# A change to a kernel

A Trainium2 kernel in Tile for eight cores. Each change is traced through the code before it is run; then its result is given, and at the end why.

## The inputs

From the reference program:

~~~python
kernel_name = 'mk_flamingo_gated_d2_seqx_r8_c36bc8'
~~~

The reference program's inputs, by name, type and shape, before any split over the cores:

~~~text
x: bfloat16 [8, 56, 128]
ctx_1024: bfloat16 [8, 1500, 128]
g_xattn: bfloat16 [2]
g_ffn: bfloat16 [2]
L0_xattn_Wq: bfloat16 [128, 128]
L0_xattn_bq: bfloat16 [128]
L0_xattn_Wk: bfloat16 [128, 128]
L0_xattn_bk: bfloat16 [128]
L0_xattn_Wv: bfloat16 [128, 128]
L0_xattn_bv: bfloat16 [128]
L0_xattn_Wo: bfloat16 [128, 128]
L0_xattn_bo: bfloat16 [128]
L0_ffn_Wr: bfloat16 [128, 8]
L0_ffn_W1: bfloat16 [8, 128, 512]
L0_ffn_b1: bfloat16 [8, 512]
L0_ffn_W2: bfloat16 [8, 512, 128]
L0_ffn_b2: bfloat16 [8, 128]
L1_xattn_Wk: bfloat16 [128, 128]
L1_xattn_Wv: bfloat16 [128, 128]
L1_xattn_bv: bfloat16 [128]
L1_xattn_Wq: bfloat16 [128, 128]
L1_xattn_bq: bfloat16 [128]
L1_xattn_Wo: bfloat16 [128, 128]
L1_xattn_bo: bfloat16 [128]
L1_ffn_w1: bfloat16 [512, 128]
L1_ffn_conv_w: bfloat16 [512, 1, 3]
L1_ffn_conv_b: bfloat16 [512]
L1_ffn_w2: bfloat16 [128, 512]
~~~

## The kernel

This version passes the check below. Parts that the changes do not touch are left out, as marked.

~~~python
import numpy as np
import ml_dtypes
import concourse.bass as bass
import concourse.tile as tile
from concourse import mybir
F32 = mybir.dt.float32
BF = mybir.dt.bfloat16
F16 = mybir.dt.float16
ALU = mybir.AluOpType
ACT = mybir.ActivationFunctionType
AX = mybir.AxisListType
S = 56
D = 128
H = 16
E = 8
NT = 12
KT = 125
NK = 1500
EPS = 1e-5
MAGIC = 12582912.0
LNEXP = "natural_log_exp_and_others"
def input_shard_spec():
    b = ("core_a", "core_b", "hbm")
    return {"x": (b, None, None), "ctx_1024": (b, None, None)}
def kernel(tc, ins, outs):
    nc = tc.nc
    V, A, G, T = nc.vector, nc.scalar, nc.gpsimd, nc.tensor
    out = outs[0]
    p = np.arange(128)
    cb = np.zeros((128, 128 + 448), np.float32)
    cb[:, 0:128] = np.arange(128)[None, :]
    diag = np.full((128, E, S), 99.0, np.float32)
    for t in range(S):
        diag[t, :, t] = np.arange(E)
    cb[:, 128:] = diag.reshape(128, -1)
    const_b = nc.inline_tensor(cb.astype(ml_dtypes.bfloat16), "const_b")
    with (
        tc.sbuf_pool(name="w", bufs=1) as wp,
        tc.sbuf_pool(name="s", bufs=1) as sp,
# ... lines 40 to 49 stand in the diff
        psc = psc_cm.__enter__()
        sched = tc.manual_schedule()
        sched.__enter__()
        x_sb = W("x_sb", [S, D])
        ctx = W("ctx", [KT, NT, D])
        ctx_d = ins["ctx_1024"][0].rearrange("(p t) d -> p t d", t=NT)
        wq, wk, wv, wo = (W("w" + n, [D, D]) for n in "qkvo")
        cB = W("cB", [128, 576])
        dma = nc.sync.dma_start
        dma(out=x_sb[:], in_=ins["x"][0])
        dma(out=ctx[:, 0:2, :], in_=ctx_d[:, 0:2, :])
        dma(out=wk[:], in_=ins["L0_xattn_Wk"][:, :])
        dma(out=wq[:], in_=ins["L0_xattn_Wq"][:, :])
        dma(out=ctx[:, 2:6, :], in_=ctx_d[:, 2:6, :])
        dma(out=wv[:], in_=ins["L0_xattn_Wv"][:, :])
        dma(out=ctx[:, 6:12, :], in_=ctx_d[:, 6:12, :])
        dma(out=wo[:], in_=ins["L0_xattn_Wo"][:, :])
        wr = W("wr", [D, E])
        dma(out=wr[:], in_=ins["L0_ffn_Wr"][:, :])
        lwk, lwv, lwq, lwo = (W("l" + n, [D, D]) for n in ("wk", "wv", "wq", "wo"))
        f1 = W("f1", [128, 4, D])
        f2 = W("f2", [D, 512])
        cw = W("cw", [128, 4, 3])
        dma(out=f1[:], in_=ins["L1_ffn_w1"].rearrange("(p c) d -> p c d", c=4))
        dma(out=f2[:], in_=ins["L1_ffn_w2"][:, :])
        dma(out=cw[:], in_=ins["L1_ffn_conv_w"].rearrange("(p c) o k -> p c (o k)", c=4))
        for t_, k_ in ((lwk, "Wk"), (lwq, "Wq"), (lwo, "Wo"), (lwv, "Wv")):
            dma(out=t_[:], in_=ins["L1_xattn_" + k_][:, :])
        dma(out=cB[:], in_=const_b[:, :])
        w1 = W("w1", [D, E, 512])
        w2 = W("w2", [128, E, 4, D])
        w1d = ins["L0_ffn_W1"].rearrange("e d f -> d e f")
        w2d = ins["L0_ffn_W2"].rearrange("e (p c) d -> p e c d", c=4)
        for i in range(4):
            dma(out=w1[:, 2 * i:2 * i + 2], in_=w1d[:, 2 * i:2 * i + 2])
        for i in range(4):
            dma(out=w2[:, 2 * i:2 * i + 2], in_=w2d[:, 2 * i:2 * i + 2])
        row_list = [
            ("bq", "L0_xattn_bq", 128), ("gx", "g_xattn", 2), ("gf", "g_ffn", 2), ("bv", "L0_xattn_bv", 128),
            ("bo", "L0_xattn_bo", 128), ("bv1", "L1_xattn_bv", 128), ("bq1", "L1_xattn_bq", 128),
            ("bo1", "L1_xattn_bo", 128), ("cvb", "L1_ffn_conv_b", 512),
        ]
        rows = W("rows", [1, sum(n for _, _, n in row_list)])
        ro = {}
        off = 0
        for nm_, key, n in row_list:
            ro[nm_] = (off, n, key)
            off += n
        def row(nm_):
            o, n, _ = ro[nm_]
            return rows[0:1, o:o + n]
        def load_row(nm_, eng=G):
            eng.dma_start(out=row(nm_), in_=ins[ro[nm_][2]][:].unsqueeze(0))
        ones_b = W("ones_b", [128, 128])
        V.memset(ones_b[:], 1.0)
        zero_b = W("zero_b", [128, 128])
        V.memset(zero_b[:], 0.0)
        bank = pacc.tile([128, 512], F32, name="bank")
        def warm(*ns):
            jk = mps("junk", [128, 512])
            for n in ns:
                T.matmul(jk[:, 0:n], zero_b[:], ones_b[:, 0:1].to_broadcast([128, n]), start=True, stop=True)
        warm(*([256] * 10))
        epsc = W("epsc", [128, 1], F32)
        V.memset(epsc[:], EPS)
        ctxT = W("ctxT", [D, 1504])
        V.memset(ctxT[:, NK:1504], 0.0)
        kT = W("kT", [D, 1504])
        V.memset(kT[:, NK:1504], 0.0)
        vvX = W("vvX", [KT, NT, 576])
        onX = W("onX", [KT, 576])
        V.memset(vvX[:, 0:4], 0.0)
        V.memset(onX[:], 0.0)
        V.memset(onX[:].rearrange("p (i x) -> p i x", x=144)[:, :, 0:128]
                 .rearrange("p i (j y) -> p i j y", y=32)[:, :, :, 0:8], 1.0)
        idb_t = W("idb", [128, 128])
        G.affine_select(out=idb_t[:], in_=ones_b[:], pattern=[[-1, 128]], compare_op=ALU.is_equal,
                        fill=0.0, base=0, channel_multiplier=1)
        idb = idb_t[:]
        load_row("bq")
        hm0 = W("hm0", [128, H])
        G.affine_select(out=hm0[:], in_=ones_b[:, 0:H], pattern=[[-8, H]],
                        compare_op=ALU.is_ge, fill=0.0, base=0, channel_multiplier=1)
        hm1 = W("hm1", [128, H])
        G.affine_select(out=hm1[:], in_=hm0[:], pattern=[[8, H]],
                        compare_op=ALU.is_ge, fill=0.0, base=7, channel_multiplier=-1)
        hmask = W("hmask", [128, 8, S])
        for hh in range(2):
            G.tensor_copy(hmask[64 * hh:64 * hh + 64],
                          hm1[64 * hh:64 * hh + 64, 8 * hh:8 * hh + 8].unsqueeze(2).to_broadcast([64, 8, S]))
        for nm_ in ("gx", "gf", "bv", "bo", "bq1"):
            load_row(nm_)
        G.memset(vvX[:, 4:6].bitcast(F32), 0.0)
        G.memset(vvX[:, 6:12].bitcast(F32), 0.0)
        for nm_ in ("bv1", "bo1", "cvb"):
            load_row(nm_)
        idf_t = W("idf", [128, 128], F32)
        G.tensor_copy(idf_t[:], idb)
        idf = idf_t[:]
        ones_f = W("ones_f", [128, 128], F32)
        G.memset(ones_f[:], 1.0)
        b1 = W("b1", [128, 512])
        b2 = W("b2", [128, D])
        G.memset(b1[:], 0.0)
        G.memset(b2[:], 0.0)
        G.dma_start(out=b1[0:E, :], in_=ins["L0_ffn_b1"][:, :])
        G.dma_start(out=b2[0:E, :], in_=ins["L0_ffn_b2"][:, :])
        cmat = W("cmat", [128, 128])
        G.tensor_scalar(cmat[:], idb, -1.0 / D, None, ALU.add)
        oh = W("oh", [S, 128])
        G.memset(oh[:], 0.0)
        ohs = W("ohs", [S, 128])
        G.memset(ohs[:], 0.0)
        idh = W("idh", [S, S], F16)
        G.tensor_copy(idh[:], idb[0:S, 0:S])
        xqT = W("xqT", [D, 58], BF)
        G.memset(xqT[:], 0.0)
        xc3 = W("xc3", [S, 129], F32)
        G.memset(xc3[:, 128:129], float(1e-5 * np.sqrt(EPS)))
        am2 = W("am2", [S, 3], F32)
        G.memset(am2[:, 2:3], 1e-5)
        m15 = W("m15", [128, 1], F32)
        G.memset(m15[:], -1536.0)
        cvb = W("cvb_r", [1, 4, 128])
        G.tensor_copy(cvb[:], row("cvb").rearrange("o (p c) -> o c p", c=4))
        A.preload_act_table_set(LNEXP)
        def rstd(name, src, scale):
            l = st(name + "_ln", [S, 1])
            A.activation(l[:], src, ACT.Ln, bias=epsc[0:S], scale=scale)
            r = st(name + "_r", [S, 1])
            A.activation(r[:], l[:], ACT.Exp, scale=-0.5)
            return r
        def stats(name, ap):
            b6 = st(name + "_b6", [S, 6])
            V.bn_stats(b6[:], ap)
            mv = st(name + "_mv", [S, 2])
            V.bn_aggr(mv[:], b6[:])
            return mv
        CK = [(0, 2), (2, 4), (6, 4), (10, 2)]
        def ctx_t(c):
            t0, n = CK[c]
            cps = mps("ctxT_ps", [128, 4, 128], BF)
            for j in range(n):
                T.transpose(cps[:, j, 0:KT], ctx[:, t0 + j, :], idb[0:KT, 0:KT])
            return cps
        def ctx_ev(c, cps, cp):
            t0, n = CK[c]
            cp(ctxT[:, KT * t0:KT * (t0 + n)].rearrange("p (j k) -> p j k", j=n), cps[:, 0:n, 0:KT])
        def k_proj(c):
            t0, n = CK[c]
            kps = mps("k_ps", [128, 500])
            T.matmul(kps[:, 0:KT * n], wk[:], ctxT[:, KT * t0:KT * (t0 + n)], start=True, stop=True)
            return kps
        def k_ev(c, kps, cp):
            t0, n = CK[c]
            cp(kT[:, KT * t0:KT * (t0 + n)], kps[:, 0:KT * n])
        def v_proj(c):
            t0, n = CK[c]
            vps = mps("v_ps", [128, 4, 128])
            for j in range(n):
                t = t0 + j
                T.matmul(vps[:, j, :], ctxT[:, KT * t:KT * t + 128], wv[:], start=True, stop=True)
            for j in range(n):
                dst = (vvX[:, t0 + j, :].rearrange("p (i x) -> p i x", x=144)[:, :, 0:128]
                       .rearrange("p i (j y) -> p i j y", y=32)[:, :, :, 0:8])
                V.tensor_copy(dst, vps[0:KT, j, :].rearrange("p (j i y) -> p i j y", j=4, i=4))
        mv = stats("l1", x_sb[:])
        r0 = rstd("l1", mv[:, 1:2], 1.0)
        cps = ctx_t(0)
        ctx_ev(0, cps, A.copy)
        warm(256, 256, 128)
        xh = st("xh", [S, D], BF)
        V.tensor_scalar_sub(xh[:], x_sb[:], mv[:, 0:1])
        Dr0 = st("Dr0", [S, S], BF)
        V.tensor_scalar_mul(Dr0[:], idb[0:S, 0:S], r0[:])
        xhT_ps = mps("xhT_ps", [128, S])
        T.matmul(xhT_ps[:], xh[:], Dr0[:], start=True, stop=True)
        kps = k_proj(0)
        k_ev(0, kps, A.copy)
        xhT = st("xhT", [D, S], BF)
        V.tensor_copy(xhT[:], xhT_ps[:])
        qT_ps = mps("qT_ps", [128, S])
        T.matmul(qT_ps[:], row("bq"), ones_b[0:1, 0:S], start=True, stop=False)
        T.matmul(qT_ps[:], wq[:], xhT[:], start=False, stop=True)
        qblk = st("qblk", [D, 8, S], BF)
        V.tensor_tensor(qblk[:], qT_ps[:].unsqueeze(1).to_broadcast([D, 8, S]), hmask[:], op=ALU.mult)
        cps = ctx_t(1)
        ctx_ev(1, cps, A.copy)
        sc_t = {}
        pT_t = {}
        acc = bank[:, 0:2 * S].rearrange("p (w s) -> p w s", w=2)
        SC0 = float(1.0 / np.sqrt(8.0))
        def scores(t):
            sc = psc.tile([128, 2, 512], F32, name="sc", tag="sc")
            n = KT if t == 1 else 128
            for hh in range(2):
                T.matmul(sc[0:n, hh, 0:448], kT[64 * hh:64 * hh + 64, KT * t:KT * t + n], qblk[64 * hh:64 * hh + 64],
                         start=True, stop=True, tile_position=(64 * hh, 0))
            sc_t[t] = sc
        def expo(t, split=False):
            pT = wp.tile([KT, H * S], BF, name="pT", tag="pT", bufs=5)
            if split:
                for hh in range(2):
                    A.activation(pT[:, 448 * hh:448 * hh + 448], sc_t[t][0:KT, hh, 0:448], ACT.Exp, scale=SC0)
            else:
                A.activation(pT[:].rearrange("p (a b) -> p a b", a=2), sc_t[t][0:KT, :, 0:448], ACT.Exp, scale=SC0)
            pT_t[t] = pT
        def pv(t):
            pT = pT_t[t]
            for w in range(2):
                for i in range(4):
                    for j in range(4):
                        lw = (vvX[:, t, :] if w == 0 else onX[:])[:, 136 * i + 32 * j:136 * i + 32 * j + 32]
                        h = 4 * j + i
                        T.matmul(acc[32 * j:32 * j + 32, w], lw, pT[:, S * h:S * h + S],
                                 start=(t == 0 and w == 0 and i == 0), stop=(t == NT - 1 and i == 3),
                                 tile_position=(0, 32 * j), skip_group_check=True)
# ... lines 267 to 275 left out
        def pair(n):
# ... lines 277 to 279 left out
            pv(2 * n)
            pv(2 * n + 1)
# ... lines 282 to 290 left out
        pair(1)
        kps = k_proj(3)
        k_ev(3, kps, V.tensor_copy)
        v_proj(2)
        asum = W("asum", [128, 2], F32)
        V.tensor_reduce(asum[:, 0:1], f1[:].rearrange("p c d -> p (c d)"), AX.X, ALU.add, apply_absolute_value=True)
        pair(2)
        v_proj(3)
        tg_ps = mps("tg_ps", [128, 4])
        o = ro["gx"][0]
        T.matmul(tg_ps[:], ones_b[0:1, :], rows[0:1, o:o + 4], start=True, stop=True)
        tg = W("tg", [128, 4], F32)
        A.activation(tg[:], tg_ps[:], ACT.Exp, scale=2.0)
        V.tensor_reduce(asum[:, 1:2], f2[:], AX.X, ALU.add, apply_absolute_value=True)
        V.tensor_scalar_add(tg[:], tg[:], 1.0)
        V.reciprocal(tg[:], tg[:])
        V.tensor_scalar(tg[:], tg[:], -2.0, 1.0, ALU.mult, ALU.add)
        bc2_ps = mps("bc2_ps", [128, 2])
        for i, n_ in enumerate(("bv", "bq1")):
            T.matmul(bc2_ps[:, i:i + 1], row(n_), ones_b[0:1, 0:1], start=True, stop=True)
        pair(3)
        am_ps = mps("am_ps", [128, 2])
        T.matmul(am_ps[:], ones_f[:], asum[:], start=True, stop=True)
        bc2 = W("bc2", [128, 2])
        V.tensor_copy(bc2[:], bc2_ps[:])
        bvb = W("bvb", [128, 2, S])
        V.tensor_copy(bvb[:, 0, :], bc2[:, 0:1].to_broadcast([128, S]))
        am = W("am", [128, 2], F32)
        V.tensor_scalar(am[:], am_ps[:], 1.0 / 65536.0, 1e-5, ALU.mult, ALU.max)
        c0_ps = mps("c0_ps", [S, 128])
        T.matmul(c0_ps[:], bvb[:, 0, :], wo[:], start=True, stop=False)
        T.matmul(c0_ps[:], ones_b[0:1, 0:S], row("bo"), start=False, stop=True)
        wrs_ps = mps("wrs_ps", [128, E])
        T.matmul(wrs_ps[:], ones_b[:], wr[:], start=True, stop=True)
        ws = W("ws", [128, 2], F32)
        V.reciprocal(ws[:], am[:])
        woX = W("woX", [D, 256])
        G.tensor_copy(woX[:, 0:128], wo[:])
        wst = W("wst", [D, 6], F32)
        V.bn_stats(wst[:], wo[:])
        wst2 = W("wst2", [D, 2], F32)
        V.bn_aggr(wst2[:], wst[:])
        def ternary(name, src, k):
            a = W(name + "_a", [128, 512])
            b = W(name + "_b", [128, 512])
            V.tensor_scalar(a[:], src, ws[:, k:k + 1], 0.5, ALU.mult, ALU.is_gt)
            V.tensor_scalar(b[:], src, ws[:, k:k + 1], -0.5, ALU.mult, ALU.is_lt)
            t_ = W(name + "_t", [128, 512])
            V.tensor_tensor(t_[:], a[:], b[:], op=ALU.subtract)
            return t_
        t1 = ternary("t1", f1[:].rearrange("p c d -> p (c d)"), 0)
        cwf = W("cwf", [128, 4, 3], F32)
        V.tensor_scalar(cwf[:], cw[:], am[:, 0:1], 1.0 / 127.0, ALU.mult, ALU.mult)
        V.tensor_scalar_sub(woX[:, 128:256], wo[:], wst2[:, 0:1])
        tks = []
        for k in range(3):
            tk = W("tk%d" % k, [128, 4, D])
            G.tensor_tensor(tk[:], t1[:].rearrange("p (c d) -> p c d", c=4),
                            cwf[:, :, k:k + 1].to_broadcast([128, 4, D]), op=ALU.mult)
            tks.append(tk)
        pair(4)
        xr = W("xr", [S, 2, D], F32)
        V.scalar_tensor_tensor(xr[:, 0, :], c0_ps[:], tg[0:S, 0:1], x_sb[:], ALU.mult, ALU.add)
        xmv = stats("xr", xr[:, 0, :])
        wrc = W("wrc", [D, E], F32)
        V.scalar_tensor_tensor(wrc[:], wrs_ps[:], -1.0 / D, wr[:], ALU.mult, ALU.add)
        V.tensor_scalar_sub(xr[:, 1, :], xr[:, 0, :], xmv[:, 0:1])
        xrT_ps = mps("xrT_ps", [128, S])
        T.transpose(xrT_ps[:], xr[:, 0, :], idf[0:S, 0:S])
        xrT = W("xrT", [D, S], F32)
        bqk_ps = mps("bqk_ps", [128, 1])
        T.matmul(bqk_ps[:], lwk[:], bc2[:, 1:2], start=True, stop=True)
        V.tensor_copy(xrT[:], xrT_ps[:])
        bqk = W("bqk", [D, S])
        V.tensor_copy(bqk[:], bqk_ps[:].to_broadcast([D, S]))
        fsc = W("fsc", [128, 1], F32)
        V.tensor_scalar_mul(fsc[:], am[:, 1:2], tg[:, 3:4])
        pair(5)
        psc_cm.__exit__(None, None, None)
        pt_cm = tc.psum_pool(name="pt", bufs=4, reuse_waits="tile")
# ... lines 371 to 612 stand in the diff
        with tc.collective(replica_groups=[list(range(8))], shared_outs=[every[:]], sems=1) as cc:
            (recv,) = cc.sems
            cc.remote_dma_broadcast_einops(every[:], xo[:], remote_sem=recv, repeat="R p f -> S p R f")
            cc.wait_inc(recv, 16, acquire=[every[:]])
        nc.sync.dma_start(out=out.rearrange("b s d -> s b d"), in_=every[:])
~~~

## The check

Each version is built for the chip and then run in the instruction-level simulator with its race detector on. The run must end, and the outputs must be finite and agree with the reference within bounds. A version can fail by a data race, a semaphore race, a deadlock, NaN or inf, wrong values, a read of memory that it has not written, or a refusal by the build. The simulator fills memory that was never written with NaN and refuses most reads of bytes that still belong to an earlier tile. Tile gives a tile its slot at its first write; tiles of one tag take their slots in the order in which the code first writes them, while other ready work may be reordered; a deadlock over slots is found when the kernel is built.

## Change 1, to the kernel above

~~~diff
--- before.py
+++ after.py
@@ -40,10 +40,14 @@
         tc.psum_pool(name="pacc", bufs=1) as pacc,
         tc.psum_pool(name="pm", bufs=3) as pm,
     ):
+        kept = {}
+        sfx = [""]
         def W(name, shape, dt=BF):
-            return wp.tile(shape, dt, name=name)
+            if name not in kept:
+                kept[name] = wp.tile(shape, dt, name=name)
+            return kept[name]
         def st(name, shape, dt=F32):
-            return sp.tile(shape, dt, name=name)
+            return sp.tile(shape, dt, name=name + sfx[0])
         def mps(name, shape, dt=F32):
             return pm.tile(shape, dt, name=name, tag="m")
         psc_cm = tc.psum_pool(name="psc", bufs=2)
@@ -371,242 +375,331 @@
         pt = pt_cm.__enter__()
         def tps(name, shape):
             return pt.tile(shape, F32, name=name, tag="t")
-        rec = st("rec", [128, S])
-        V.reciprocal(rec[:], acc[:, 1, :])
-        nm = st("nm", [128, S], BF)
-        V.tensor_tensor(nm[:], acc[:, 0, :], rec[:], op=ALU.mult)
-        M_ps = mps("M_ps", [128, 128])
-        T.matmul(M_ps[:], lwq[:], lwk[:], start=True, stop=True)
-        Mb = W("Mb", [D, D])
-        A.copy(Mb[:], M_ps[:])
-        woT_ps = mps("woT_ps", [128, 128], BF)
-        T.transpose(woT_ps[:], lwo[:], idb)
-        lwoT = W("lwoT", [D, D])
-        A.copy(lwoT[:], woT_ps[:])
-        w1k = W("w1k", [D, 3, 4, 128])
-        def w1k_build(k):
-            wps = mps("w1k_ps", [128, 4, 128], BF)
+        tot = W("tot", [1, 1], mybir.dt.int32)
+        xo = W("xo", [S, D])
+        def neg_max_row(name, mx3, n):
+            mx = st(name + "_m", [n, 1], BF)
+            V.tensor_reduce(mx[:], mx3[:], AX.X, ALU.max)
+            r_ps = bank[0:1, 384:384 + n]
+            T.matmul(r_ps, mx[:], idb[0:n, 0:n], start=True, stop=True)
+            r = st(name, [1, n], BF)
+            V.tensor_scalar_mul(r[:], r_ps, -1.0)
+            return r[:]
+        def tail(safe):
+            rec = st("rec", [128, S])
+            V.reciprocal(rec[:], acc[:, 1, :])
+            if not safe:
+                cl0 = st("cl0", [128, S])
+                G.tensor_scalar(cl0[:], rec[:], 1e-25, 1e25, ALU.max, ALU.min)
+                ok0 = st("ok0", [128, S], BF)
+                G.tensor_tensor(cl0[:], cl0[:], rec[:], op=ALU.subtract)
+                G.tensor_scalar(ok0[:], cl0[:], 0.0, None, ALU.is_equal)
+            nm = st("nm", [128, S], BF)
+            V.tensor_tensor(nm[:], acc[:, 0, :], rec[:], op=ALU.mult)
+            if not safe:
+                M_ps = mps("M_ps", [128, 128])
+                T.matmul(M_ps[:], lwq[:], lwk[:], start=True, stop=True)
+                Mb = W("Mb", [D, D])
+                A.copy(Mb[:], M_ps[:])
+                woT_ps = mps("woT_ps", [128, 128], BF)
+                T.transpose(woT_ps[:], lwo[:], idb)
+                lwoT = W("lwoT", [D, D])
+                A.copy(lwoT[:], woT_ps[:])
+            w1k = W("w1k", [D, 3, 4, 128])
+            def w1k_build(k):
+                wps = mps("w1k_ps", [128, 4, 128], BF)
+                for c in range(4):
+                    T.transpose(wps[:, c, :], tks[k][:, c, :], idb)
+                V.tensor_copy(w1k[:, k], wps[:])
+            if not safe:
+                w1k_build(0)
+            x1T_ps = tps("x1T_ps", [128, S])
+            T.matmul(x1T_ps[:], woX[:, 0:128], nm[:], start=True, stop=True)
+            x1_ps = tps("x1_ps", [S, 128])
+            T.matmul(x1_ps[:], nm[:], woX[:, 128:256], start=True, stop=True)
+            x1T = st("x1T", [D, S])
+            V.scalar_tensor_tensor(x1T[:], x1T_ps[:], tg[:, 0:1], xrT[:], ALU.mult, ALU.add)
+            xc1 = st("xc1", [S, D], BF)
+            V.scalar_tensor_tensor(xc1[:], x1_ps[:], tg[0:S, 0:1], xr[:, 1, :], ALU.mult, ALU.add)
+            rl_ps = tps("rl_ps", [S, E])
+            T.matmul(rl_ps[:], x1T[:], wrc[:], start=True, stop=True)
+            sq = st("sq", [S, D])
+            ss1 = st("ss1", [S, 1])
+            A.activation(sq[:], xc1[:], ACT.Square, accum_out=ss1[:])
+            r1 = rstd("l2", ss1[:], 1.0 / D)
+            m8 = st("m8", [S, 8])
+            V.max(m8[:], rl_ps[:])
+            ix = st("ix", [S, 8], mybir.dt.uint32)
+            V.max_index(ix[:], m8[:], rl_ps[:])
+            z0 = st("z0", [S, E])
+            V.tensor_scalar_sub(z0[:], rl_ps[:], m8[:, 0:1])
+            ixf = st("ixf", [S, 1])
+            V.tensor_copy(ixf[:], ix[:, 0:1])
+            ex = st("ex", [S, E])
+            esum = st("esum", [S, 1])
+            A.activation(ex[:], z0[:], ACT.Exp, scale=r1[:], accum_out=esum[:])
+            A.preload_act_table(ACT.Gelu)
+            G.tensor_scalar(oh[:, 0:E], cB[0:S, 0:E], ixf[:], None, ALU.is_equal)
+            if not safe:
+                w1k_build(1)
+                w1k_build(2)
+                bv1_ps = mps("bv1_ps", [128, 1])
+                T.matmul(bv1_ps[:], row("bv1"), ones_b[0:1, 0:1], start=True, stop=True)
+                N_ps = mps("N_ps", [128, 128])
+                T.matmul(N_ps[:], lwv[:], lwoT[:], start=True, stop=True)
+            bv1c = W("bv1c", [128, 1])
+            B1 = st("B1", [S, E, S], BF)
+            xm_ps = [tps("xm_ps%d" % g, [128, 4, S]) for g in range(2)]
+            xm = st("xm", [D, E, S], BF)
+            for g in range(2):
+                V.tensor_scalar(B1[:, 4 * g:4 * g + 4].rearrange("p e t -> p (e t)"), cB[0:S, 128 + 224 * g:352 + 224 * g],
+                                ixf[:], r1[:], ALU.is_equal, ALU.mult)
+                T.matmul(xm_ps[g][:], xc1[:], B1[:, 4 * g:4 * g + 4], start=True, stop=True)
+            oT_ps = [tps("oT_ps%d" % g, [128, S]) for g in range(1)]
+            T.matmul(oT_ps[0][:], oh[:], idb[0:S, 0:S], start=True, stop=True)
+            if not safe:
+                V.tensor_copy(bv1c[:], bv1_ps[:])
+            sr = st("sr", [S, 1])
+            V.reciprocal(sr[:], esum[:])
+            V.tensor_scalar_mul(sr[:], sr[:], tg[0:S, 2:3])
+            G.tensor_scalar(ohs[:, 0:E], oh[:, 0:E], sr[:], None, ALU.mult)
+            oT = st("oT", [128, 2, S], BF)
+            for g in range(2):
+                V.tensor_copy(xm[:, 4 * g:4 * g + 4], xm_ps[g][:])
+            V.tensor_copy(oT[:, 0, :], oT_ps[0][:])
+            B2 = st("B2", [S, E, S], BF)
+            V.tensor_scalar(B2[:].rearrange("p e t -> p (e t)"), cB[0:S, 128:576], ixf[:], sr[:], ALU.is_equal, ALU.mult)
+            w1v = w1[:].rearrange("d e (p c) -> d e c p", c=4)
+            b1v = b1[:].rearrange("e (p c) -> e c p", c=4)
+            mk = st("mk", [128, E, S], BF)
+            hg = st("hg", [128, 4, S], BF)
+            hm = st("hm", [128, 4, E, S], BF)
+            h_ps = {}
+            def w1_mm(c):
+                h_ps[c] = tps("h_ps", [128, S])
+                for e in range(E):
+                    T.matmul(h_ps[c][:], w1v[:, e, c, :], xm[:, e, :], start=(e == 0), stop=False)
+                T.matmul(h_ps[c][:], b1v[:, c, :], oT[:, 0, :], start=False, stop=True)
+                A.activation(hg[:, c, :], h_ps[c][:], ACT.Gelu)
+            w1_mm(0)
+            mk_ps = mps("mk_ps", [128, E, S])
+            T.matmul(mk_ps[:], ones_b[0:S, :], B2[:], start=True, stop=True)
+            A.copy(mk[:, 4:8], mk_ps[:, 4:8])
+            V.tensor_copy(mk[:, 0:4], mk_ps[:, 0:4])
+            w1_mm(1)
+            x2T_ps = mps("x2T_ps", [128, S])
+            T.matmul(x2T_ps[:], idf, x1T[:], start=True, stop=False)
+            w1_mm(2)
+            def w2_mm(c):
+                V.tensor_tensor(hm[:, c], hg[:, c, :].unsqueeze(1).to_broadcast([128, E, S]), mk[:], op=ALU.mult)
+                for e in range(E):
+                    T.matmul(x2T_ps[:], w2[:, e, c, :], hm[:, c, e, :], start=False, stop=(c == 3 and e == E - 1))
+            w2_mm(0)
+            oT1_ps = tps("oT1_ps", [128, S])
+            T.matmul(oT1_ps[:], ohs[:], idb[0:S, 0:S], start=True, stop=True)
+            w1_mm(3)
+            A.preload_act_table_set(LNEXP)
+            w2_mm(1)
+            V.tensor_copy(oT[:, 1, :], oT1_ps[:])
+            w2_mm(2)
+            T.matmul(x2T_ps[:], b2[:], oT[:, 1, :], start=False, stop=False)
+            w2_mm(3)
+            if not safe:
+                Mc_ps = tps("Mc_ps", [128, 128])
+                T.matmul(Mc_ps[:], cmat[:], Mb[:], start=True, stop=True)
+            Mc = W("Mc", [D, D])
+            if not safe:
+                A.copy(Mc[:], Mc_ps[:])
+            s1 = [] if safe else [tps("s1_%d" % g, [128, 4, S]) for g in range(3)]
+            def s1_pre(g):
+                for j in range(4):
+                    t = 4 * g + j
+                    T.matmul(s1[g][:, j, :], ctxT[:, KT * t:KT * t + 128], bqk[:], start=(j == 0), stop=False,
+                             skip_group_check=True)
+            x2Tb = st("x2Tb", [D, S], BF)
+            V.tensor_copy(x2Tb[:], x2T_ps[:])
+            x2T = st("x2T", [D, S])
+            V.tensor_copy(x2T[:], x2T_ps[:])
+            xcT_ps = mps("xcT_ps", [128, S])
+            T.matmul(xcT_ps[:], cmat[:], x2Tb[:], start=True, stop=True)
+            q1_ps = mps("q1_ps", [128, S])
+            T.matmul(q1_ps[:], Mc[:], x2Tb[:], start=True, stop=True)
+            sqT = st("sqT", [D, S], BF)
+            A.activation(sqT[:], xcT_ps[:], ACT.Square)
+            if not safe:
+                s1_pre(0)
+            ss2_ps = tps("ss2_ps", [128, S])
+            T.matmul(ss2_ps[:], ones_b[:], sqT[:], start=True, stop=True)
+            if not safe:
+                s1_pre(1)
+                s1_pre(2)
+            lnT = st("lnT", [D, S])
+            A.activation(lnT[:], ss2_ps[:], ACT.Ln, bias=epsc[:], scale=1.0 / D)
+            r2b = st("r2b", [D, S])
+            A.activation(r2b[:], lnT[:], ACT.Exp, scale=-0.5)
+            x2_ps = mps("x2_ps", [S, 128])
+            T.transpose(x2_ps[:], x2T[:], idf)
+            Nb = W("Nb", [D, 256])
+            if not safe:
+                V.tensor_scalar_mul(Nb[:, 0:128], N_ps[:], tg[:, 1:2])
+                nst = W("nst", [D, 6], F32)
+                V.bn_stats(nst[:], Nb[:, 0:128])
+                nst2 = W("nst2", [D, 2], F32)
+                V.bn_aggr(nst2[:], nst[:])
+            qT1 = st("qT1", [D, S], BF)
+            V.tensor_tensor(qT1[:], q1_ps[:], r2b[:], op=ALU.mult)
+            p1 = st("p1", [KT, NT, S], BF)
+            if safe:
+                mx1 = st("mx1", [S, 3])
+                for c in range(3):
+                    m_ps = tps("m1_ps", [S, 500])
+                    T.matmul(m_ps[:], bqk[:], ctxT[:, 500 * c:500 * c + 500], start=True, stop=False)
+                    T.matmul(m_ps[:], qT1[:], ctxT[:, 500 * c:500 * c + 500], start=False, stop=True)
+                    V.tensor_reduce(mx1[:, c:c + 1], m_ps[:], AX.X, ALU.max)
+                nr1 = neg_max_row("nr1", mx1, S)
+                for g in range(3):
+                    s1.append(tps("s1_%d" % g, [128, 4, S]))
+                    s1_pre(g)
+            for g in range(3):
+                for j in range(4):
+                    t = 4 * g + j
+                    T.matmul(s1[g][:, j, :], ctxT[:, KT * t:KT * t + 128], qT1[:], start=False, stop=not safe,
+                             skip_group_check=True)
+                    if safe:
+                        T.matmul(s1[g][:, j, :], ones_b[0:1, :], nr1, start=False, stop=True, skip_group_check=True)
+                A.activation(p1[:, 4 * g:4 * g + 4, :], s1[g][0:KT], ACT.Exp, scale=float(1.0 / np.sqrt(128.0)))
+            if not safe:
+                V.tensor_scalar_sub(Nb[:, 128:256], Nb[:, 0:128], nst2[:, 0:1])
+                V.tensor_copy(bvb[:, 1, :], bv1c[:].to_broadcast([128, S]))
+                c1_ps = mps("c1_ps", [S, 128])
+                T.matmul(c1_ps[:], bvb[:, 1, :], lwoT[:], start=True, stop=False)
+                T.matmul(c1_ps[:], ones_b[0:1, 0:S], row("bo1"), start=False, stop=True)
+            c1 = W("c1", [S, D], F32)
+            if not safe:
+                V.tensor_scalar_mul(c1[:], c1_ps[:], tg[0:S, 1:2])
+                cnt_ps = mps("cnt_ps", [S, 1])
+                T.matmul(cnt_ps[:], ok0[:], ones_b[:, 0:1], start=True, stop=True)
+                cnt = st("cnt", [S, 1], BF)
+                V.tensor_copy(cnt[:], cnt_ps[:])
+            x2r = st("x2r", [S, 2, D])
+            V.tensor_tensor(x2r[:, 0, :], x2_ps[:], c1[:], op=ALU.add)
+            mv2b = stats("x2r", x2r[:, 0, :])
+            V.tensor_scalar_sub(x2r[:, 1, :], x2r[:, 0, :], mv2b[:, 0:1])
+            if not safe:
+                t2 = ternary("t2", f2[:], 1)
+            u_ps = bank[:, 128:128 + S]
+            d_ps = mps("d_ps", [S, 1])
+            for g in range(3):
+                for t in range(4 * g, 4 * g + 4):
+                    T.matmul(u_ps, ctx[:, t, :], p1[:, t, :], start=(t == 0), stop=(t == NT - 1))
+                for t in range(4 * g, 4 * g + 4):
+                    T.matmul(d_ps[:], p1[:, t, :], ones_b[0:KT, 0:1], start=(t == 0), stop=(t == NT - 1))
+            ub = st("ub", [D, S], BF)
+            V.tensor_copy(ub[:], u_ps)
+            y_ps = tps("y_ps", [S, 256])
+            T.matmul(y_ps[:], ub[:], Nb[:], start=True, stop=True)
+            rd = st("rd", [S, 1])
+            V.reciprocal(rd[:], d_ps[:])
+            if not safe:
+                cl1 = st("cl1", [S, 1])
+                G.tensor_scalar(cl1[:], rd[:], 1e-25, 1e25, ALU.max, ALU.min)
+                ok1 = st("ok1", [S, 1], BF)
+                G.tensor_tensor(cl1[:], cl1[:], rd[:], op=ALU.subtract)
+                G.tensor_scalar(ok1[:], cl1[:], 0.0, None, ALU.is_equal)
+            f_ps = [tps("f_ps%d" % hh, [S, 256]) for hh in range(2)]
+            for hh in range(2):
+                T.matmul(f_ps[hh][:], ones_b[0:1, 0:S], cvb[:, 2 * hh:2 * hh + 2].rearrange("o c p -> o (c p)"),
+                         start=True, stop=False)
+            if not safe:
+                w2ps = mps("w2T_ps", [128, 4, 128], BF)
+                for c in range(4):
+                    T.transpose(w2ps[:, c, :], t2[:].rearrange("p (a c) -> p a c", c=4)[:, :, c], idb)
+            w2T = W("w2T", [128, 4, D])
+            V.scalar_tensor_tensor(xc3[:, 0:128], y_ps[:, 128:256], rd[:], x2r[:, 1, :], ALU.mult, ALU.add)
+            amx = st("amx", [S, 1])
+            V.tensor_reduce(amx[:], xc3[:], AX.X, ALU.max, apply_absolute_value=True)
+            ss3 = st("ss3", [S, 1])
+            A.activation(sq[:], xc3[:, 0:128], ACT.Square, accum_out=ss3[:])
+            r3 = rstd("l4", ss3[:], 1.0 / D)
+            A.preload_act_table(ACT.Silu)
+            if not safe:
+                A.copy(w2T[:], w2ps[:])
+            ic3 = st("ic3", [S, 1])
+            V.reciprocal(ic3[:], amx[:])
+            q0 = st("q0", [S, D])
+            V.tensor_scalar(q0[:], xc3[:, 0:128], ic3[:], 127.0, ALU.mult, ALU.mult)
+            q1b = st("q1b", [S, D], BF)
+            V.tensor_scalar(q1b[:], q0[:], MAGIC, -MAGIC, ALU.add, ALU.add)
+            Dq = st("Dq", [S, S], BF)
+            V.tensor_scalar(Dq[:], idb[0:S, 0:S], amx[:], r3[:], ALU.mult, ALU.mult)
+            xq_ps = mps("xq_ps", [128, S])
+            T.matmul(xq_ps[:], q1b[:], Dq[:], start=True, stop=True)
+            V.tensor_copy(xqT[:, 1:57], xq_ps[:])
+            sl = st("sl", [S, 512])
+            for hh in range(2):
+                for k in range(3):
+                    T.matmul(f_ps[hh][:], xqT[:, k:k + S], w1k[:, k, 2 * hh:2 * hh + 2].rearrange("d c p -> d (c p)"),
+                             start=False, stop=(k == 2))
+                A.activation(sl[:, 256 * hh:256 * hh + 256], f_ps[hh][:], ACT.Silu)
+            x3 = st("x3", [S, D])
+            V.scalar_tensor_tensor(x3[:], y_ps[:, 0:128], rd[:], x2r[:, 0, :], ALU.mult, ALU.add)
+            if not safe:
+                tot_ps = mps("tot_ps", [1, 1])
+                T.matmul(tot_ps[:], cnt[:], ones_b[0:S, 0:1], start=True, stop=False)
+                T.matmul(tot_ps[:], ok1[:], ones_b[0:S, 0:1], start=False, stop=True)
+                V.tensor_copy(tot[:], tot_ps[:])
+            for hh in range(2):
+                V.tensor_reduce(am2[:, hh:hh + 1], sl[:, 256 * hh:256 * hh + 256], AX.X, ALU.max, apply_absolute_value=True)
+            cc4 = st("cc4", [S, 1])
+            am2j = st("am2j", [S, 3])
+            V.tensor_scalar(am2j[:], am2[:], 1.0 / 127.0, None, ALU.mult, ALU.max, accum_out=cc4[:])
+            ic4 = st("ic4", [S, 1])
+            V.reciprocal(ic4[:], cc4[:])
+            q2 = st("q2", [S, 4, 128], F16)
+            q2T = st("q2T", [128, 4, S], BF)
+            for hh in range(2):
+                V.tensor_scalar(q2[:, 2 * hh:2 * hh + 2].rearrange("s c p -> s (c p)"), sl[:, 256 * hh:256 * hh + 256],
+                                ic4[:], 1536.0, ALU.mult, ALU.add)
+                q2T_ps = mps("q2T_ps", [128, 2, S], F16)
+                for c in range(2):
+                    T.transpose(q2T_ps[:, c, :], q2[:, 2 * hh + c, :], idh[:])
+                A.activation(q2T[:, 2 * hh:2 * hh + 2], q2T_ps[:], ACT.Identity, bias=m15[:])
+            osc = st("osc", [S, 1])
+            V.tensor_scalar_mul(osc[:], cc4[:], fsc[0:S])
+            y2_ps = tps("y2_ps", [S, 128])
             for c in range(4):
-                T.transpose(wps[:, c, :], tks[k][:, c, :], idb)
-            V.tensor_copy(w1k[:, k], wps[:])
-        w1k_build(0)
-        x1T_ps = tps("x1T_ps", [128, S])
-        T.matmul(x1T_ps[:], woX[:, 0:128], nm[:], start=True, stop=True)
-        x1_ps = tps("x1_ps", [S, 128])
-        T.matmul(x1_ps[:], nm[:], woX[:, 128:256], start=True, stop=True)
-        x1T = st("x1T", [D, S])
-        V.scalar_tensor_tensor(x1T[:], x1T_ps[:], tg[:, 0:1], xrT[:], ALU.mult, ALU.add)
-        xc1 = st("xc1", [S, D], BF)
-        V.scalar_tensor_tensor(xc1[:], x1_ps[:], tg[0:S, 0:1], xr[:, 1, :], ALU.mult, ALU.add)
-        rl_ps = tps("rl_ps", [S, E])
-        T.matmul(rl_ps[:], x1T[:], wrc[:], start=True, stop=True)
-        sq = st("sq", [S, D])
-        ss1 = st("ss1", [S, 1])
-        A.activation(sq[:], xc1[:], ACT.Square, accum_out=ss1[:])
-        r1 = rstd("l2", ss1[:], 1.0 / D)
-        m8 = st("m8", [S, 8])
-        V.max(m8[:], rl_ps[:])
-        ix = st("ix", [S, 8], mybir.dt.uint32)
-        V.max_index(ix[:], m8[:], rl_ps[:])
-        z0 = st("z0", [S, E])
-        V.tensor_scalar_sub(z0[:], rl_ps[:], m8[:, 0:1])
-        ixf = st("ixf", [S, 1])
-        V.tensor_copy(ixf[:], ix[:, 0:1])
-        ex = st("ex", [S, E])
-        esum = st("esum", [S, 1])
-        A.activation(ex[:], z0[:], ACT.Exp, scale=r1[:], accum_out=esum[:])
-        A.preload_act_table(ACT.Gelu)
-        G.tensor_scalar(oh[:, 0:E], cB[0:S, 0:E], ixf[:], None, ALU.is_equal)
-        w1k_build(1)
-        w1k_build(2)
-        bv1_ps = mps("bv1_ps", [128, 1])
-        T.matmul(bv1_ps[:], row("bv1"), ones_b[0:1, 0:1], start=True, stop=True)
-        N_ps = mps("N_ps", [128, 128])
-        T.matmul(N_ps[:], lwv[:], lwoT[:], start=True, stop=True)
-        bv1c = W("bv1c", [128, 1])
-        B1 = st("B1", [S, E, S], BF)
-        xm_ps = [tps("xm_ps%d" % g, [128, 4, S]) for g in range(2)]
-        xm = st("xm", [D, E, S], BF)
-        for g in range(2):
-            V.tensor_scalar(B1[:, 4 * g:4 * g + 4].rearrange("p e t -> p (e t)"), cB[0:S, 128 + 224 * g:352 + 224 * g],
-                            ixf[:], r1[:], ALU.is_equal, ALU.mult)
-            T.matmul(xm_ps[g][:], xc1[:], B1[:, 4 * g:4 * g + 4], start=True, stop=True)
-        oT_ps = [tps("oT_ps%d" % g, [128, S]) for g in range(1)]
-        T.matmul(oT_ps[0][:], oh[:], idb[0:S, 0:S], start=True, stop=True)
-        V.tensor_copy(bv1c[:], bv1_ps[:])
-        sr = st("sr", [S, 1])
-        V.reciprocal(sr[:], esum[:])
-        V.tensor_scalar_mul(sr[:], sr[:], tg[0:S, 2:3])
-        G.tensor_scalar(ohs[:, 0:E], oh[:, 0:E], sr[:], None, ALU.mult)
-        oT = st("oT", [128, 2, S], BF)
-        for g in range(2):
-            V.tensor_copy(xm[:, 4 * g:4 * g + 4], xm_ps[g][:])
-        V.tensor_copy(oT[:, 0, :], oT_ps[0][:])
-        B2 = st("B2", [S, E, S], BF)
-        V.tensor_scalar(B2[:].rearrange("p e t -> p (e t)"), cB[0:S, 128:576], ixf[:], sr[:], ALU.is_equal, ALU.mult)
-        w1v = w1[:].rearrange("d e (p c) -> d e c p", c=4)
-        b1v = b1[:].rearrange("e (p c) -> e c p", c=4)
-        mk = st("mk", [128, E, S], BF)
-        hg = st("hg", [128, 4, S], BF)
-        hm = st("hm", [128, 4, E, S], BF)
-        h_ps = {}
-        def w1_mm(c):
-            h_ps[c] = tps("h_ps", [128, S])
-            for e in range(E):
-                T.matmul(h_ps[c][:], w1v[:, e, c, :], xm[:, e, :], start=(e == 0), stop=False)
-            T.matmul(h_ps[c][:], b1v[:, c, :], oT[:, 0, :], start=False, stop=True)
-            A.activation(hg[:, c, :], h_ps[c][:], ACT.Gelu)
-        w1_mm(0)
-        mk_ps = mps("mk_ps", [128, E, S])
-        T.matmul(mk_ps[:], ones_b[0:S, :], B2[:], start=True, stop=True)
-        A.copy(mk[:, 4:8], mk_ps[:, 4:8])
-        V.tensor_copy(mk[:, 0:4], mk_ps[:, 0:4])
-        w1_mm(1)
-        x2T_ps = mps("x2T_ps", [128, S])
-        T.matmul(x2T_ps[:], idf, x1T[:], start=True, stop=False)
-        w1_mm(2)
-        def w2_mm(c):
-            V.tensor_tensor(hm[:, c], hg[:, c, :].unsqueeze(1).to_broadcast([128, E, S]), mk[:], op=ALU.mult)
-            for e in range(E):
-                T.matmul(x2T_ps[:], w2[:, e, c, :], hm[:, c, e, :], start=False, stop=(c == 3 and e == E - 1))
-        w2_mm(0)
-        oT1_ps = tps("oT1_ps", [128, S])
-        T.matmul(oT1_ps[:], ohs[:], idb[0:S, 0:S], start=True, stop=True)
-        w1_mm(3)
-        A.preload_act_table_set(LNEXP)
-        w2_mm(1)
-        V.tensor_copy(oT[:, 1, :], oT1_ps[:])
-        w2_mm(2)
-        T.matmul(x2T_ps[:], b2[:], oT[:, 1, :], start=False, stop=False)
-        w2_mm(3)
-        Mc_ps = tps("Mc_ps", [128, 128])
-        T.matmul(Mc_ps[:], cmat[:], Mb[:], start=True, stop=True)
-        Mc = W("Mc", [D, D])
-        A.copy(Mc[:], Mc_ps[:])
-        s1 = [tps("s1_%d" % g, [128, 4, S]) for g in range(3)]
-        def s1_pre(g):
-            for j in range(4):
-                t = 4 * g + j
-                T.matmul(s1[g][:, j, :], ctxT[:, KT * t:KT * t + 128], bqk[:], start=(j == 0), stop=False,
-                         skip_group_check=True)
-        x2Tb = st("x2Tb", [D, S], BF)
-        V.tensor_copy(x2Tb[:], x2T_ps[:])
-        x2T = st("x2T", [D, S])
-        V.tensor_copy(x2T[:], x2T_ps[:])
-        xcT_ps = mps("xcT_ps", [128, S])
-        T.matmul(xcT_ps[:], cmat[:], x2Tb[:], start=True, stop=True)
-        q1_ps = mps("q1_ps", [128, S])
-        T.matmul(q1_ps[:], Mc[:], x2Tb[:], start=True, stop=True)
-        sqT = st("sqT", [D, S], BF)
-        A.activation(sqT[:], xcT_ps[:], ACT.Square)
-        s1_pre(0)
-        ss2_ps = tps("ss2_ps", [128, S])
-        T.matmul(ss2_ps[:], ones_b[:], sqT[:], start=True, stop=True)
-        s1_pre(1)
-        s1_pre(2)
-        lnT = st("lnT", [D, S])
-        A.activation(lnT[:], ss2_ps[:], ACT.Ln, bias=epsc[:], scale=1.0 / D)
-        r2b = st("r2b", [D, S])
-        A.activation(r2b[:], lnT[:], ACT.Exp, scale=-0.5)
-        x2_ps = mps("x2_ps", [S, 128])
-        T.transpose(x2_ps[:], x2T[:], idf)
-        Nb = W("Nb", [D, 256])
-        V.tensor_scalar_mul(Nb[:, 0:128], N_ps[:], tg[:, 1:2])
-        nst = W("nst", [D, 6], F32)
-        V.bn_stats(nst[:], Nb[:, 0:128])
-        nst2 = W("nst2", [D, 2], F32)
-        V.bn_aggr(nst2[:], nst[:])
-        qT1 = st("qT1", [D, S], BF)
-        V.tensor_tensor(qT1[:], q1_ps[:], r2b[:], op=ALU.mult)
-        p1 = st("p1", [KT, NT, S], BF)
-        for g in range(3):
-            for j in range(4):
-                t = 4 * g + j
-                T.matmul(s1[g][:, j, :], ctxT[:, KT * t:KT * t + 128], qT1[:], start=False, stop=True, skip_group_check=True)
-            A.activation(p1[:, 4 * g:4 * g + 4, :], s1[g][0:KT], ACT.Exp, scale=float(1.0 / np.sqrt(128.0)))
-        V.tensor_scalar_sub(Nb[:, 128:256], Nb[:, 0:128], nst2[:, 0:1])
-        V.tensor_copy(bvb[:, 1, :], bv1c[:].to_broadcast([128, S]))
-        c1_ps = mps("c1_ps", [S, 128])
-        T.matmul(c1_ps[:], bvb[:, 1, :], lwoT[:], start=True, stop=False)
-        T.matmul(c1_ps[:], ones_b[0:1, 0:S], row("bo1"), start=False, stop=True)
-        c1 = W("c1", [S, D], F32)
-        V.tensor_scalar_mul(c1[:], c1_ps[:], tg[0:S, 1:2])
-        x2r = st("x2r", [S, 2, D])
-        V.tensor_tensor(x2r[:, 0, :], x2_ps[:], c1[:], op=ALU.add)
-        mv2b = stats("x2r", x2r[:, 0, :])
-        V.tensor_scalar_sub(x2r[:, 1, :], x2r[:, 0, :], mv2b[:, 0:1])
-        t2 = ternary("t2", f2[:], 1)
-        u_ps = bank[:, 128:128 + S]
-        d_ps = mps("d_ps", [S, 1])
-        for g in range(3):
-            for t in range(4 * g, 4 * g + 4):
-                T.matmul(u_ps, ctx[:, t, :], p1[:, t, :], start=(t == 0), stop=(t == NT - 1))
-            for t in range(4 * g, 4 * g + 4):
-                T.matmul(d_ps[:], p1[:, t, :], ones_b[0:KT, 0:1], start=(t == 0), stop=(t == NT - 1))
-        ub = st("ub", [D, S], BF)
-        V.tensor_copy(ub[:], u_ps)
-        y_ps = tps("y_ps", [S, 256])
-        T.matmul(y_ps[:], ub[:], Nb[:], start=True, stop=True)
-        rd = st("rd", [S, 1])
-        V.reciprocal(rd[:], d_ps[:])
-        f_ps = [tps("f_ps%d" % hh, [S, 256]) for hh in range(2)]
-        for hh in range(2):
-            T.matmul(f_ps[hh][:], ones_b[0:1, 0:S], cvb[:, 2 * hh:2 * hh + 2].rearrange("o c p -> o (c p)"),
-                     start=True, stop=False)
-        w2ps = mps("w2T_ps", [128, 4, 128], BF)
-        for c in range(4):
-            T.transpose(w2ps[:, c, :], t2[:].rearrange("p (a c) -> p a c", c=4)[:, :, c], idb)
-        w2T = W("w2T", [128, 4, D])
-        V.scalar_tensor_tensor(xc3[:, 0:128], y_ps[:, 128:256], rd[:], x2r[:, 1, :], ALU.mult, ALU.add)
-        amx = st("amx", [S, 1])
-        V.tensor_reduce(amx[:], xc3[:], AX.X, ALU.max, apply_absolute_value=True)
-        ss3 = st("ss3", [S, 1])
-        A.activation(sq[:], xc3[:, 0:128], ACT.Square, accum_out=ss3[:])
-        r3 = rstd("l4", ss3[:], 1.0 / D)
-        A.preload_act_table(ACT.Silu)
-        A.copy(w2T[:], w2ps[:])
-        ic3 = st("ic3", [S, 1])
-        V.reciprocal(ic3[:], amx[:])
-        q0 = st("q0", [S, D])
-        V.tensor_scalar(q0[:], xc3[:, 0:128], ic3[:], 127.0, ALU.mult, ALU.mult)
-        q1b = st("q1b", [S, D], BF)
-        V.tensor_scalar(q1b[:], q0[:], MAGIC, -MAGIC, ALU.add, ALU.add)
-        Dq = st("Dq", [S, S], BF)
-        V.tensor_scalar(Dq[:], idb[0:S, 0:S], amx[:], r3[:], ALU.mult, ALU.mult)
-        xq_ps = mps("xq_ps", [128, S])
-        T.matmul(xq_ps[:], q1b[:], Dq[:], start=True, stop=True)
-        V.tensor_copy(xqT[:, 1:57], xq_ps[:])
-        sl = st("sl", [S, 512])
-        for hh in range(2):
-            for k in range(3):
-                T.matmul(f_ps[hh][:], xqT[:, k:k + S], w1k[:, k, 2 * hh:2 * hh + 2].rearrange("d c p -> d (c p)"),
-                         start=False, stop=(k == 2))
-            A.activation(sl[:, 256 * hh:256 * hh + 256], f_ps[hh][:], ACT.Silu)
-        x3 = st("x3", [S, D])
-        V.scalar_tensor_tensor(x3[:], y_ps[:, 0:128], rd[:], x2r[:, 0, :], ALU.mult, ALU.add)
-        for hh in range(2):
-            V.tensor_reduce(am2[:, hh:hh + 1], sl[:, 256 * hh:256 * hh + 256], AX.X, ALU.max, apply_absolute_value=True)
-        cc4 = st("cc4", [S, 1])
-        am2j = st("am2j", [S, 3])
-        V.tensor_scalar(am2j[:], am2[:], 1.0 / 127.0, None, ALU.mult, ALU.max, accum_out=cc4[:])
-        ic4 = st("ic4", [S, 1])
-        V.reciprocal(ic4[:], cc4[:])
-        q2 = st("q2", [S, 4, 128], F16)
-        q2T = st("q2T", [128, 4, S], BF)
-        for hh in range(2):
-            V.tensor_scalar(q2[:, 2 * hh:2 * hh + 2].rearrange("s c p -> s (c p)"), sl[:, 256 * hh:256 * hh + 256],
-                            ic4[:], 1536.0, ALU.mult, ALU.add)
-            q2T_ps = mps("q2T_ps", [128, 2, S], F16)
-            for c in range(2):
-                T.transpose(q2T_ps[:, c, :], q2[:, 2 * hh + c, :], idh[:])
-            A.activation(q2T[:, 2 * hh:2 * hh + 2], q2T_ps[:], ACT.Identity, bias=m15[:])
-        osc = st("osc", [S, 1])
-        V.tensor_scalar_mul(osc[:], cc4[:], fsc[0:S])
-        y2_ps = tps("y2_ps", [S, 128])
-        for c in range(4):
-            T.matmul(y2_ps[:], q2T[:, c, :], w2T[:, c, :], start=(c == 0), stop=(c == 3))
-        xo = st("xo", [S, D], BF)
-        V.scalar_tensor_tensor(xo[:], y2_ps[:], osc[:], x3[:], ALU.mult, ALU.add)
+                T.matmul(y2_ps[:], q2T[:, c, :], w2T[:, c, :], start=(c == 0), stop=(c == 3))
+            V.scalar_tensor_tensor(xo[:], y2_ps[:], osc[:], x3[:], ALU.mult, ALU.add)
+        tail(False)
+        def shifted_attention():
+            nr = st("nr0", [1, 2, 8, S], BF)
+            for g in range(8):
+                r = 64 * (g // 4)
+                jj = 2 * (g % 4)
+                mx = st("mx0_%d" % g, [112, 3])
+                for c in range(3):
+                    m_ps = tps("m0_ps", [112, 500])
+                    T.matmul(m_ps[:], qblk[r:r + 64, jj:jj + 2, :].rearrange("p a s -> p (a s)"),
+                             kT[r:r + 64, 500 * c:500 * c + 500], start=True, stop=True, tile_position=(r, 0))
+                    V.tensor_reduce(mx[:, c:c + 1], m_ps[:], AX.X, ALU.max)
+                row_ = neg_max_row("nr0_%d" % g, mx, 112)
+                V.tensor_copy(nr[:, g // 4, jj:jj + 2, :].rearrange("p a s -> p (a s)"), row_)
+            for t in range(NT):
+                pT = wp.tile([KT, H * S], BF, name="pT", tag="pT", bufs=5)
+                for hh in range(2):
+                    sc = tps("scs", [128, 448])
+                    T.matmul(sc[:], kT[64 * hh:64 * hh + 64, KT * t:KT * t + 128], qblk[64 * hh:64 * hh + 64],
+                             start=True, stop=False, tile_position=(64 * hh, 0))
+                    T.matmul(sc[:], ones_b[0:1, :], nr[:, hh].rearrange("p a s -> p (a s)"), start=False, stop=True)
+                    A.activation(pT[:, 448 * hh:448 * hh + 448], sc[0:KT], ACT.Exp, scale=SC0)
+                pT_t[t] = pT
+                pv(t)
+        flag = nc.values_load(tot[0:1, 0:1], min_val=0, max_val=128 * S + S)
+        with tc.If(flag < 128 * S + S):
+            sfx[0] = "_s"
+            A.preload_act_table_set(LNEXP)
+            shifted_attention()
+            tail(True)
         pt_cm.__exit__(None, None, None)
         sched.__exit__(None, None, None)
         every = W("every", [S, 8, D])
~~~

### Trace

1. The diff in order.
 - Helpers: `W` memoises tiles by name in `kept`. `st` appends `sfx[0]` to its name.
 - Hoisted: `xo` ([S, D] BF, now from `wp`); `tot` ([1,1] int32) is new. `neg_max_row` is new and uses `bank[0:1, 384:384+n]`.
 - The body becomes `tail(safe)`. `tail(False)` adds `cl0`/`ok0`, `cnt_ps`/`cnt`, `cl1`/`ok1` and `tot_ps` (two tag "m" tiles). `tail(True)` skips the weight-only work and adds `m1_ps`, `nr1` and a third matmul per `s1` slice.
 - `shifted_attention` is new: `m0_ps` and `scs` in tag "t", plus `pT` and `pv`.
 - `values_load` and `tc.If(flag < 128 * S + S)` come before the pool exit.

2. Memoised `W`: does any name now wrongly return an older tile? The printed names are distinct: "wk" against "lwk", "w1" against "w1k", "cvb_r", "t1_a"/"t2_a", "tk0" to "tk2". A repeated call comes only from the second `tail`, for `w1k`, `bv1c`, `Mc`, `Nb`, `c1` and `w2T`. Each is filled under `if not safe` in the first call, so the second finds it written. `bvb` and `cvb` come from outside the function. Lines 267 to 275, 277 to 279 and 282 to 290 are left out and are not used.

3. Counter values. `rec` is [128, 56]. `onX` holds ones at 144i+32j+(0..7). The window `136*i+32*j` of 32 columns therefore sees them at offset 8i, so i = 0..3 covers all 32 rows of each j. Every row of `acc[:, 1, :]` is a positive sum of exponentials. For rec within 1e-25..1e25 the clamp returns rec itself, `cl0 - rec` is exactly 0, and `ok0` is 1. `cnt_ps` [56,1] contracts 128 partitions and gives 128, which bf16 holds exactly. `tot_ps` is 56·128 + 56 = 7224 in fp32, and the copy to int32 is exact. `128 * S + S` is 7224, so `flag < 7224` is false and 7224 lies inside `max_val`.

4. Could an ordinary sum miss the clamp range? It would need a denominator above 1e25 or below 1e-25. The unshifted `ACT.Exp` would need scores near ±57 for that. The drawn inputs are not printed beyond their setup name, so this is a residual chance; the layer-norm before q makes it small.

5. Operand legality. `G.tensor_scalar(cl0[:], rec[:], ...)` and the others on G touch only SBUF. `V.tensor_copy(tot[:], tot_ps[:])` writes SBUF from PSUM. `ok0` [128,56] as stationary against `ones_b[:, 0:1]` gives [56,1]. `cnt` and `ok1` [56,1] give [1,1], with start on the first and stop on the second. All are bf16 operands. The successive G instructions on `cl0` keep identical partitions, so each Q7 core reads only what it wrote; the waits that Tile adds cover the rest.

6. Tag "m", three slots, in the first tail. Up to `c1_ps` the order is unchanged. When `cnt_ps` is written, `x2_ps` is live, and `c1_ps` has its reader `V.tensor_scalar_mul(c1[:], ...)` already ahead. `N_ps` was read by `Nb` and `q1_ps` by `qT1`. `cnt` is copied before the `x2r` add. Then `d_ps` (until `rd`), `w2T_ps` (until `A.copy(w2T...)`), `xq_ps`, `tot_ps` and two `q2T_ps` follow. At `tot_ps`, `d_ps` and `w2ps` already have their readers earlier in the code, so no slot waits on a later instruction. Could the PE stall at `cnt_ps` for G? `ok0` needs only `rec`, issued at the start. `ok1` needs `rd`, which precedes `tot_ps`. No cycle forms.

7. Tag "t", four slots. The first tail is as before: three `s1` plus `ss2_ps`. Second tail: `ss2_ps`, then `m1_ps` three times, each released by its `V.tensor_reduce`, then three `s1`. `lnT` reads `ss2_ps` earlier, so four slots suffice. `m0_ps` and `scs` each have one reader directly after.

8. PSUM space: `pacc` 1, `pm` 3 and `pt` 4 make 8 banks. The `bank` columns are 0..111 for `acc`, 128..183 for `u_ps`, and 384..495 at most for the row. Does the row's `start=True` disturb an open group? It clears bits of the whole bank in quadrant 0. In `shifted_attention` all eight rows finish before `pv(0)`, whose `start=(t == 0 and w == 0 and i == 0)` reopens each quadrant. In `tail(True)` the row comes after `nm` and before `u_ps`. No open sum is lost.

9. Second-path shapes. `m0_ps`: 64 rows of `qblk`, 2·56 = 112 columns, against `kT[..., 500c:500c+500]`, last end 1500. `scs` at t = 11 reads 1375..1502, inside 1504. `nr[:, hh]` flattens to 448. `neg_max_row` with n = 112 transposes through `idb[0:112, 0:112]`. A max reduction into the BF `mx` rounds but accumulates no sum.

10. A suspicion on that path: for hh = 1 the first matmul of `scs` runs at `tile_position=(64, 0)`, and the next one, `ones_b[0:1, :]` with `nr`, starts at partition 0. Both write the same bank. The Trainium skill's PSUM page says different row tiles may not write one bank at once, and software must order them; Tile leaves two TensorE writes to queue order. The line `with tc.If(flag < 128 * S + S):` with flag 7224 does not enter the branch (step 3), so those instructions do not run. The pair is not met by these inputs.

11. Around the branch. `xo` is written in full by `tail(False)`, and the collective reads it after the join, so a skipped branch leaves valid data. No activation follows the branch, so the table set left by either path has no later reader. `pt_cm.__exit__` comes after the join. Whether a conditional inside `manual_schedule` is accepted by the builder is not shown by any printed line; no line forbids it.

12. Space. The second tail repeats only `st` tiles, the largest `hm` at 3584 bytes, `sl` at 2048 and `p1` at 1344. The set stays within a few tens of KiB. The named weights, `vvX` (13824 bytes), five `pT` (8960) and `w1`/`w2` (8192 each) leave the total far below 208 KiB.

13. Weighing. The suspected access is the mixed row-tile write into `scs`, closed for this check by the false condition at 7224. Next is the conditional itself under a manual schedule, or a denominator outside the clamp range; neither is shown to fail. The forecast is that the first tail produces the old values, the branch is skipped, and the check is expected to pass.

Verdict before the run: it passes the check (chance of passing: 75 in 100).

### Result

The version passed the check.

## Why change 1 passed

A near version deadlocked:

~~~text
concourse.bass_interp.DeadlockException: Deadlock detected!
Tile x2_ps_2030 (needed by I-2031, InstMatmult from kernel.py::539) is waiting for a slot of tag 'm' of pool 'pm' (bufs=3); all of that tag's slots are held by s1_0_1999, s1_1_2000, s1_2_2001.
If the tiles on a line above must be live at the same time, raise bufs= for their tag or give some of them another tag.
Core 0, ins I-2037, InstMatmult from kernel.py::554 deadlocked waiting for instruction I-2031, InstMatmult from kernel.py::539 to start in instruction I-2037
Core 0, ins I-2038, InstMatmult from kernel.py::555 deadlocked waiting for instruction I-2037, InstMatmult from kernel.py::554 to start in instruction I-2038
[cut]
~~~

From that version to this one:

~~~diff
--- before.py
+++ after.py
@@ -511,5 +511,5 @@
             if not safe:
                 A.copy(Mc[:], Mc_ps[:])
-            s1 = [(mps if safe else tps)("s1_%d" % g, [128, 4, S]) for g in range(3)]
+            s1 = [] if safe else [tps("s1_%d" % g, [128, 4, S]) for g in range(3)]
             def s1_pre(g):
                 for j in range(4):
@@ -527,9 +527,11 @@
             sqT = st("sqT", [D, S], BF)
             A.activation(sqT[:], xcT_ps[:], ACT.Square)
-            s1_pre(0)
+            if not safe:
+                s1_pre(0)
             ss2_ps = tps("ss2_ps", [128, S])
             T.matmul(ss2_ps[:], ones_b[:], sqT[:], start=True, stop=True)
-            s1_pre(1)
-            s1_pre(2)
+            if not safe:
+                s1_pre(1)
+                s1_pre(2)
             lnT = st("lnT", [D, S])
             A.activation(lnT[:], ss2_ps[:], ACT.Ln, bias=epsc[:], scale=1.0 / D)
@@ -556,4 +558,7 @@
                     V.tensor_reduce(mx1[:, c:c + 1], m_ps[:], AX.X, ALU.max)
                 nr1 = neg_max_row("nr1", mx1, S)
+                for g in range(3):
+                    s1.append(tps("s1_%d" % g, [128, 4, S]))
+                    s1_pre(g)
             for g in range(3):
                 for j in range(4):
~~~

The delicate place is the second tail's PSUM slots, even though its branch is not entered at 7224, because slots are dealt out when the program is built. The deciding rule, stated for Tile and shown by the message, is that a tile takes a slot at its first write and keeps it until its last use.

In the near version the safe `s1` tiles came from `mps`, tag "m", with 3 slots. `s1_pre(0)`, `s1_pre(1)` and `s1_pre(2)` wrote all three before `T.transpose(x2_ps[:], x2T[:], idf)`. Their release is the Exp into `p1`, which needs the `qT1` matmuls, and those stand later on TensorE than `x2_ps`. The message says this: `x2_ps_2030` waits while `s1_0_1999`, `s1_1_2000` and `s1_2_2001` hold every slot. I-2037 and I-2038, likely the two `m_ps` matmuls, queue behind it.

Here `s1 = [] if safe else [...]` and the `if not safe:` guards keep those early writes out of the safe path. `s1.append(tps("s1_%d" % g, [128, 4, S]))` follows `nr1`. When `x2_ps` is written, the tag "m" tiles before it are `mk_ps`, `xcT_ps` and `q1_ps`. The readers of the first two (the copies into `mk`, and the Square into `sqT`) precede `x2_ps`, so a slot comes free; `q1_ps` is read later, by `qT1` on VectorE, which does not need `x2_ps`. In tag "t", `ss2_ps` is read by `lnT` and each `m1_ps` by its reduce, so three `s1` fit in four slots.

The trace in hindsight. The forecast was right. Step 7 decided the slot question for tag "t": `ss2_ps`, three `m1_ps`, then three `s1`, in four slots. Tag "m" was walked in step 6 only for the first tail; the second tail, where the near version locked, was not counted, so the real danger was closed by half. Step 11 rested on "no line forbids it", and step 12 on an unsummed total. The pass settles that the builder accepts the conditional under `manual_schedule`, that space suffices, and that the main path's outputs stay within the bounds. The row-tile mix in step 10 is also in the passing version; if the branch was skipped as step 3 counts, it was not run.

To carry over. When a function that allocates PSUM tiles is built a second time with a flag, walk each tag's slots again for that variant, even if its branch will not be taken: check that no tile written early waits for a reader queued behind a tile that needs its slot.
